# A change to a kernel

A Trainium2 kernel in raw Bass. Each change is traced through the code before it is run; then its result is given, and at the end why.

## The inputs

From the reference program:

~~~python
kernel_name = 'mk_adaln_d1_jaxref_r8_7e01bd'
~~~

The reference program's inputs, by name, type and shape:

~~~text
L0_attn_x: float32 [16, 256, 256]
L0_attn_w_qkv: float32 [768, 256]
L0_attn_b_qkv: float32 [768]
L0_attn_w_o: float32 [256, 256]
L0_attn_b_o: float32 [256]
L0_ffn_router_w: float32 [8, 256]
L0_ffn_gate_w: float32 [8, 512, 256]
L0_ffn_up_w: float32 [8, 512, 256]
L0_ffn_down_w: float32 [8, 256, 512]
L0_c: float32 [16, 256]
L0_wmod: float32 [256, 1536]
~~~

## The kernel

This version passes the check below. Parts that the changes do not touch are left out, as marked.

~~~python
from contextlib import ExitStack
import concourse.bass as bass
from concourse import mybir
F32 = mybir.dt.float32
F16 = mybir.dt.float16
ALU = mybir.AluOpType
ACT = mybir.ActivationFunctionType
AX = mybir.AxisListType
P = 128
B, S, D = 16, 256, 256
H, HD = 16, 16
E, I = 8, 512
KD = D // P
TT = S // P
NT = B * TT
PAIRS = H // 2
GROUPS = H // 4
# ... lines 18 to 21 left out
WS = 256.0
# ... lines 23 to 25 left out
VW = 32
QB = S // VW
STACK = 3 * HD
EARLY = 2
LATE = E - EARLY
TB = 512
NB = B * S // TB
BT = TB // P
IJ = I // P
CHUNKS = EARLY * IJ
# ... lines 36 to 39 left out
class Batch:
    def __init__(self, half, par):
        self.half, self.par = half, par
        self.n = 2 * half + par
    def at(self, d):
        p = self.par + d
        return Batch(self.half + p // 2, p % 2)
    @property
    def real(self):
        return not isinstance(self.n, int) or 0 <= self.n < B
def wait(engine, sem, value):
    if isinstance(value, int) and value <= 0:
        return
    engine.wait_ge(sem, value)
def adaln_block(nc, x, wqkv_t, bqkv_p, wo_t, b_o, router_t, gate_t, up_t, down_t, c_t, wmod, out):
    with ExitStack() as ctx:
        def sb(name, shape, dt=F32):
            return ctx.enter_context(nc.sbuf_tensor(name, shape, dt))
# ... lines 58 to 65 left out
        wq_h = sb("wq_h", [P, KD, 3 * D], F16)
# ... lines 67 to 79 left out
        halfpow = sb("halfpow", [P, TT])
        eps = sb("eps", [P, TT])
        xa = sb("xa", [P, 2, TT, D])
        xr = sb("xr", [P, 2, TT, D])
        qst = sb("qst", [P, 2, PAIRS, S], F16)
        kst = sb("kst", [P, 2, PAIRS, S], F16)
        vx = sb("vx", [P, 2, TT, H, VW])
        prob = sb("prob", [P, 2, 4, TT, S])
        bn1 = sb("bn1", [P, TT, 6])
        parts1 = sb("parts1", [P, TT, 4])
# ... lines 90 to 101 stand in the diff
        hl = sb("hl", [P, KD, S], F16)
        q32 = sb("q32", [P, KD, S])
        qh = sb("qh", [P, KD, S], F16)
        ql = sb("ql", [P, KD, S], F16)
# ... lines 106 to 110 left out
        tq = sb("tq", [P, GROUPS, QB, VW])
        rec = sb("rec", [P, GROUPS, QB])
        at = sb("at", [P, KD, QB, 2 * HD])
# ... lines 114 to 125 left out
        before = sb("before", [P, TT, E, E])
        ties = sb("ties", [P, TT, E, E])
        cum = sb("cum", [P, TT, E])
        gate_s, gate_m = xn2[0:B, :, :], h2T[0:B, :, :]
# ... lines 130 to 146 left out
        gb_bc = at[:, :, :, :].rearrange("p k q c -> p k (q c)")
        x1l = tq[:, :, :, :].rearrange("p g q c -> p g (q c)")
# ... lines 149 to 157 left out
        wq32 = accf[:, o_qkv:o_wo].rearrange("p (k n) -> p k n", k=KD)
# ... lines 159 to 164 left out
        staged_dn = staged[:, 2 * KD * I:STAGED]
        q_d = nc.dram_tensor("q_scratch", [2, 2, D, S], F16, kind="Internal").ap()
        k_d = nc.dram_tensor("k_scratch", [2, 2, D, S], F16, kind="Internal").ap()
        x1_d = nc.dram_tensor("residual", [B, S, D], F32, kind="Internal").ap()
# ... lines 169 to 179 stand in the diff
            y_done acc_ready gb_in fin_mul fin_add out_done
            gue_done the_ready sge_ready hfe_ready hideh_ready hidel_ready ye_done x1f_in last_in last_mul last_add""".split()
        s = {n: sem(n) for n in names}
        x_in = [sem(f"x_in{p}") for p in range(2)]
        stack_in = [sem(f"stack_in{p}") for p in range(2)]
        xr_in = [sem(f"xr_in{p}") for p in range(2)]
        x1_out = [sem(f"x1_out{p}") for p in range(2)]
        nm_in = [sem(f"nm_in{p}") for p in range(2)]
# ... lines 188 to 194 stand in the diff
            for n in range(-3, 4):
                if n in between:
                    between[n]()
                iteration(Batch(n // 2, n % 2))
            with engine.Fori(2, (B - 2) // 2) as half:
                iteration(Batch(half, 0))
                iteration(Batch(half, 1))
            for n in range(B - 2, B + 2):
                if n in between:
                    between[n]()
                iteration(Batch(n // 2, n % 2))
# ... lines 206 to 220 left out
        def _(sp):
            def load_x(m):
                wait(sp, s["xn1_ready"], TT * (m.n - 1))
                sp.dma_start(xa[:, m.par, :, :],
                             x[bass.ds(m.n, 1)].rearrange("a (t p) d -> p (a t) d", p=P)).then_inc(x_in[m.par], 16)
# ... lines 226 to 230 left out
            sp.dma_start(wq32, wqkv_t.rearrange("(k p) n -> p k n", p=P)).then_inc(s["wqkv_in"], 16)
            sp.dma_start(wmod32[:, :, 2 * D:6 * D], wmod_rows[:, :, 2 * D:6 * D]).then_inc(s["wmod_rest_in"], 16)
            sp.dma_start(wo32, wo_t.rearrange("(k p) n -> p k n", p=P)).then_inc(s["wo_in"], 16)
            by_quadrant = wo_t.rearrange("(k l i d) n -> l i d k n", l=2, i=4, d=HD)
            for l in range(2):
                for i in range(4):
                    row = VW * i + HD * l
                    sp.dma_start(wop32[row:row + HD, :, :], by_quadrant[l, i]).then_inc(s["wop_in"], 16)
# ... lines 239 to 246 left out
            def store_gates():
                wait(sp, s["gates_ready"], 2)
# ... lines 249 to 252 left out
            def iteration(c):
                n, o, ahead = c.at(1), c.at(-1), c.at(2)
                if ahead.real and not (isinstance(ahead.n, int) and ahead.n == 0):
                    load_x(ahead)
                if n.real:
                    wait(sp, stack_in[n.par], 12 * 16 * n.half)
                    wait(sp, s["qh_ready"], n.n + 1)
                    wait(sp, s["ql_ready"], n.n + 1)
                    for part, src in enumerate((qh, ql)):
                        sp.dma_start(q_d[n.par, part].rearrange("(k p) s -> p k s", p=P), src[:, :, :]).then_inc(s["scr_written"], 16)
# ... lines 263 to 271 left out
                if n.real:
                    wait(sp, s["kh_ready"], n.n + 1)
                    wait(sp, s["kl_ready"], n.n + 1)
                    for part, src in enumerate((kh, kl)):
                        sp.dma_start(k_d[n.par, part].rearrange("(k p) s -> p k s", p=P), src[:, :, :]).then_inc(s["scr_written"], 16)
                    wait(sp, s["scr_written"], 64 * (n.n + 1))
                    wait(sp, s["scT_done"], PAIRS * n.n - PAIRS)
                    for odd in range(2):
                        for r, (qpart, kpart) in enumerate(((0, 0), (0, 1), (1, 0))):
                            row = 64 * odd + HD * r
                            for stack, scratch, part in ((qst, q_d, qpart), (kst, k_d, kpart)):
                                src = scratch[n.par, part].rearrange("(s o d) t -> o d s t", o=2, d=HD)[odd]
                                sp.dma_start(stack[row:row + HD, n.par, :, :], src).then_inc(stack_in[n.par], 16)
                if o.real:
                    wait(sp, s["x1_ready"], o.n + 1)
                    sp.dma_start(x1_d[bass.ds(o.n, 1)].rearrange("a (t p) d -> p (a t) d", p=P),
                                 xr[:, o.par, :, :]).then_inc(x1_out[o.par], 16)
                if c.real:
# ... lines 290 to 292 left out
                    sp.dma_start(ga_bc[:, :], gates_d[0, bass.ds(c.n, 1), :].rearrange("a d -> (a d)").partition_broadcast(P)).then_inc(s["ga_in"], 16)
# ... lines 294 to 299 left out
            run_stage_one(sp, iteration, {-1: load_first, 0: store_gates, 1: lambda: load_next(1), B - 2: lambda: load_next(2)})
# ... lines 301 to 323 left out
        def _(pool):
# ... lines 325 to 328 left out
            pool.memset(halfpow[:, :], -0.5).then_inc(s["pow_ready"], 1)
            pool.memset(eps[:, :], EPS).then_inc(s["pow_ready"], 1)
# ... lines 331 to 337 left out
            def clear_acc():
                pool.wait_ge(s["mod_done"], 3)
                pool.wait_ge(s["bov_done"], 1)
                pool.wait_ge(s["siluc_ready"], 1)
                pool.wait_ge(s["wsplit_h"], 3)
# ... lines 343 to 353 stand in the diff
                    pool.tensor_tensor(hid_el[:, i // IJ, i % IJ, :], hf_e[:, i % 2, :], hid_eh[:, i // IJ, i % IJ, :],
# ... lines 355 to 360 stand in the diff
                    pool.tensor_tensor(hl[:, :, :], hT[:, :, :], hh[:, :, :], ALU.subtract).then_inc(s["hl_ready"], 1)
                hidden_low(a, 0)
                hidden_low(a, 1)
                if n.real:
                    wait(pool, s["qh_ready"], n.n + 1)
                    pool.tensor_tensor(ql[:, :, :], q32[:, :, :], qh[:, :, :], ALU.subtract).then_inc(s["ql_ready"], 1)
                    wait(pool, s["kh_ready"], n.n + 1)
                    wait(pool, s["scr_written"], 64 * n.n)
                    pool.tensor_tensor(kl[:, :, :], k32[:, :, :], kh[:, :, :], ALU.subtract).then_inc(s["kl_ready"], 1)
                hidden_low(a, 2)
                if o.real:
                    wait(pool, s["ah_ready"], o.n + 1)
                    pool.tensor_tensor(al[:, :, :], aT[:, :, :], ah[:, :, :], ALU.subtract).then_inc(s["al_ready"], 1)
                hidden_low(a, 3)
                hidden_low(a, 4)
                if o.real:
                    wait(pool, s["proj_ready"], o.n + 1)
                    wait(pool, s["ga_in"], 16 * (o.n + 1))
                    pool.tensor_tensor(proj[:, :, :], proj[:, :, :], ga_bc[:, :].unsqueeze(1).to_broadcast([P, TT, D]),
                                       ALU.mult).then_inc(s["gated_ready"], 1)
                    wait(pool, s["gated_ready"], o.n + 1)
                    wait(pool, xr_in[o.par], 16 * (o.half + 1))
                    tile = xr[:, o.par, :, :]
# ... lines 384 to 394 stand in the diff
                pool.wait_ge(s["gb_in"], 16 * (blk + 1))
                wait(pool, s["out_done"], 16 * blk)
                for b in range(2):
                    pool.tensor_tensor(fin[:, TT * b:TT * (b + 1), :], acc[:, bass.ds(BT * blk + TT * b, TT), :],
                                       gb_bc[:, b, :].unsqueeze(1).to_broadcast([P, TT, D]), ALU.mult).then_inc(s["fin_mul"], 1)
                pool.wait_ge(s["x1f_in"], 16 * (blk + 1))
                pool.wait_ge(s["fin_mul"], 2 * (blk + 1))
                pool.tensor_tensor(fin, fin, x1f, ALU.add).then_inc(s["fin_add"], 1)
            finish(0)
            with pool.Fori(1, NB - 1) as blk:
                finish(blk)
        @block.scalar
# ... lines 407 to 418 stand in the diff
            def split_dn(place, e):
                act.wait_ge(s["dn_in"], 16 * (e + 1))
                act.activation(dn_h[:, place, :, :].rearrange("p j d -> p (j d)"), staged_dn, ACT.Copy, scale=WS).then_inc(s["wdn_h"], 1)
            def first_late(j):
                if j == 0:
                    act.wait_ge(s["gu_in"], 32 * (EARLY + 1))
                    act.wait_ge(s["gue_done"], CHUNKS * (B - 1) + IJ)
                split_gu(0, j)
            def tanh_piece(c, a, i):
                if a.real:
                    wait(act, s["gue_done"], CHUNKS * a.n + i + 1)
                    wait(act, s["sge_ready"], CHUNKS * a.n + i)
                    act.activation(th_e[:, :], bank[:, early_bank(c, i), 0:S], ACT.Tanh, scale=0.5 / GU_SCALE).then_inc(s["the_ready"], 1)
            def hidden_high(a, i):
                if a.real:
                    wait(act, s["hfe_ready"], CHUNKS * a.n + i + 1)
# ... lines 435 to 441 stand in the diff
                        wait(act, s["scT_done"], PAIRS * c.n + pair + 1)
                        if pair % 2 == 0:
                            wait(act, s["pv_done"], GROUPS * c.n + pair // 2 - 1)
                        r = 2 * (pair % 2)
                        act.activation(prob[:, pair // 2 % 2, r:r + 2, :, :].rearrange("p a b c -> p (a b c)"),
                                       bank[:, r:r + 2, :].rearrange("p a b -> p (a b)"),
                                       ACT.Exp, scale=1.0 / SS).then_inc(s["exp_done"], 1)
                if isinstance(c.n, int) and c.n == B + 1:
                    tanh_piece(c, a, 0)
                    for i in range(1, CHUNKS):
# ... lines 452 to 455 left out
                    hidden_high(a, CHUNKS - 1)
# ... lines 457 to 460 left out
                if n.real:
                    if isinstance(n.n, int) and n.n == 0:
                        act.wait_ge(s["modv_ready"], 2)
                        act.wait_ge(s["bias_s_ready"], 2)
                    wait(act, s["t1_done"], n.n + 1)
                    wait(act, s["hl_ready"], n.n)
                    modulated(hT, misc[0], 0, n.n, "hT_ready")
                    wait(act, s["hT_ready"], 2 * (n.n + 1))
                    wait(act, s["vp_done"], n.n)
                    act.activation(hh[:, :, :], hT[:, :, :], ACT.Copy).then_inc(s["hh_ready"], 1)
# ... lines 471 to 473 left out
                if n.real:
                    wait(act, s["qp_done"], n.n + 1)
                    wait(act, s["ql_ready"], n.n)
                    for m in range(2):
                        act.activation(q32[:, m, :], misc[1][:, m, :], ACT.Identity, scale=QS / GU_SCALE,
                                       bias=bias_s[:, m:m + 1]).then_inc(s["q32_ready"], 1)
                    wait(act, s["q32_ready"], 2 * (n.n + 1))
                    wait(act, s["scr_written"], 64 * n.n)
                    act.activation(qh[:, :, :], q32[:, :, :], ACT.Copy).then_inc(s["qh_ready"], 1)
                tanh_piece(c, a, 2)
                if n.real:
                    wait(act, s["kp_done"], n.n + 1)
                    wait(act, s["kl_ready"], n.n)
                    for m in range(2):
                        act.activation(k32[:, m, :], misc[0][:, m, :], ACT.Identity, scale=XS / GU_SCALE,
                                       bias=bias_s[:, 2 + m:3 + m]).then_inc(s["k32_ready"], 1)
                    wait(act, s["k32_ready"], 2 * (n.n + 1))
                    act.activation(kh[:, :, :], k32[:, :, :], ACT.Copy).then_inc(s["kh_ready"], 1)
                hidden_high(a, 2)
                tanh_piece(c, a, 3)
                if o.real:
                    wait(act, s["aT_ready"], o.n + 1)
                    wait(act, s["op_done"], o.n)
                    act.activation(ah[:, :, :], aT[:, :, :], ACT.Copy).then_inc(s["ah_ready"], 1)
                if n.real:
                    wait(act, s["vp_done"], n.n + 1)
                    wait(act, s["pv_done"], GROUPS * (n.n - 1))
                    if isinstance(n.n, int) and n.n < 2:
                        act.wait_ge(s["consts_ready"], 4)
                    for t in range(TT):
                        act.activation(vx[:, n.par, t, :, 0:HD], misc[0][:, t, :].rearrange("p (h d) -> p h d", h=H),
                                       ACT.Copy, scale=1.0 / GU_SCALE).then_inc(s["v_ready"], 1)
# ... lines 506 to 510 left out
                if isinstance(c.n, int) and c.n == 1:
                    split_early(1)
                exponentials(0)
                exponentials(1)
                tanh_piece(c, a, 6)
# ... lines 516 to 521 stand in the diff
                hidden_high(a, 7)
                if o.real:
                    if isinstance(o.n, int) and o.n == 0:
                        act.wait_ge(s["modv_ready"], 4)
                    wait(act, s["t2_done"], o.n + 1)
                    wait(act, s["h2l_ready"], o.n)
                    modulated(h2T, misc[1], 1, o.n, "h2T_ready")
                exponentials(6)
                if o.real:
                    wait(act, s["h2T_ready"], 2 * (o.n + 1))
                    act.activation(h2h[:, :, bass.ds(S * o.n, S)], h2T[:, :, :], ACT.Copy).then_inc(s["h2h_ready"], 1)
                exponentials(7)
                if o.real:
# ... lines 535 to 540 stand in the diff
                act.activation(wo_h[:, :, :], wop32, ACT.Copy, scale=WS).then_inc(s["wsplit_h"], 1)
                act.activation(wr_h[:, :, :], wr32, ACT.Copy, scale=WS).then_inc(s["wsplit_h"], 1)
            def split_early(e):
                act.wait_ge(s["gu_in"], 32 * (e + 1))
# ... lines 545 to 551 stand in the diff
                    wait(act, s["gu_done"], done + j + 1)
                    wait(act, s["sg_ready"], done + j - 1)
                    act.activation(th[j % 2], bank[:, 2 * (j % 2), :], ACT.Tanh, scale=0.5 / GU_SCALE).then_inc(s["th_ready"], 1)
                    wait(act, s["hf_ready"], done + j + 1)
                    act.activation(hid_h[:, par, j, :], hf[j % 2], ACT.Copy).then_inc(s["hidh_ready"], 1)
# ... lines 557 to 565 left out
        def _(dve):
            dve.wait_ge(s["tanhc_ready"], 1)
            dve.scalar_tensor_tensor(out=silu_c[:, :, :], in0=tanh_c[:, :, :], scalar=1.0, in1=c32,
                                     op0=ALU.add, op1=ALU.mult).then_inc(s["siluc_ready"], 1)
            def split_gu(place, count, j):
                dve.wait_ge(s["wgu_h"], count)
                dve.scalar_tensor_tensor(out=gu_l[:, place, j, :].rearrange("p (g m) -> p g m", g=2 * KD),
                                         in0=staged_gu[:, :, j * P:(j + 1) * P], scalar=WS,
                                         in1=gu_h[:, place, j, :].rearrange("p (g m) -> p g m", g=2 * KD),
                                         op0=ALU.mult, op1=ALU.subtract).then_inc(s["wgu_l"], 1)
            def split_dn(place, e):
                dve.wait_ge(s["wdn_h"], e + 1)
                dve.scalar_tensor_tensor(out=dn_l[:, place, :, :].rearrange("p j d -> p (j d)"), in0=staged_dn, scalar=WS,
                                         in1=dn_h[:, place, :, :].rearrange("p j d -> p (j d)"),
                                         op0=ALU.mult, op1=ALU.subtract).then_inc(s["wdn_l"], 1)
# ... lines 581 to 584 left out
            def modulation(norm):
# ... lines 586 to 588 left out
                dve.tensor_scalar(kept[:, 0, :], made[:, 0, :], XS / 2, None, ALU.mult).then_inc(s["modv_ready"], 1)
                dve.tensor_scalar(kept[:, 1, :], made[:, 1, :], XS / 2, XS, ALU.mult, ALU.add).then_inc(s["modv_ready"], 1)
            def modulation_and_weights():
                modulation(0)
                dve.wait_ge(s["bias_in"], 16)
                dve.tensor_copy(bvb[:, :, :], bias_p[:, 4:6].unsqueeze(2).to_broadcast([P, KD, P])).then_inc(s["bvb_ready"], 1)
                for first, scale in ((0, QS), (2, XS)):
                    dve.tensor_scalar(bias_s[:, first:first + 2], bias_p[:, first:first + 2], scale, None,
                                      ALU.mult).then_inc(s["bias_s_ready"], 1)
                split_weights(0, wq_l, wq32, wq_h)
            def split_weights(count, lo, full, hi):
                dve.wait_ge(s["wsplit_h"], count + 1)
                dve.scalar_tensor_tensor(out=lo[:, :, :], in0=full, scalar=WS, in1=hi[:, :, :],
                                         op0=ALU.mult, op1=ALU.subtract).then_inc(s["wsplit_l"], 1)
            def gates():
                dve.wait_ge(s["mod_done"], 3)
                rows = bank[0:B, 5, :].rearrange("b (g d) -> b g d", g=2)
                dve.tensor_scalar(gate_r[:, :, :], rows, 0.5, None, ALU.mult).then_inc(s["gr_ready"], 1)
                dve.wait_ge(s["gr_ready"], 1)
                dve.tensor_scalar(gate_s[:, :, :], gate_r[:, :, :], 0.0, 2.0, ALU.is_ge, ALU.mult).then_inc(s["gr_ready"], 1)
                dve.wait_ge(s["gr_ready"], 2)
                dve.scalar_tensor_tensor(out=gate_m[:, :, :], in0=gate_s[:, :, :], scalar=-1.0, in1=gate_r[:, :, :],
                                         op0=ALU.add, op1=ALU.mult).then_inc(s["gr_ready"], 1)
                dve.wait_ge(s["gr_ready"], 3)
                for g, scale in enumerate((1.0, 1.0 / WS)):
                    dve.tensor_scalar(gate_m[:, g, :], gate_m[:, g, :], GATE_MIN, scale, ALU.max, ALU.mult).then_inc(s["gr_ready"], 1)
                dve.wait_ge(s["gr_ready"], 5)
                for g in range(2):
                    dve.scalar_tensor_tensor(out=gate_r[:, g, :], in0=gate_s[:, g, :], scalar=-1.0, in1=gate_m[:, g, :],
                                             op0=ALU.add, op1=ALU.mult).then_inc(s["gates_ready"], 1)
# ... lines 619 to 621 left out
                dve.tensor_tensor(bo_bc[:, :], bank[:, 7, 0:D], bo_bc[:, :], ALU.add).then_inc(s["bov_ready"], 1)
            def statistics(stats, parts, mv, of, src, n):
                stats_sem, halves_sem, parts_sem, mv_sem = (s[f"{name}{of}_ready"] for name in ("st", "halves", "parts", "mv"))
                for t in range(TT):
                    dve.bn_stats(stats[:, t, :], src[:, t, :]).then_inc(stats_sem, 1)
                wait(dve, stats_sem, TT * (n + 1))
                even, odd = stats[:, :, 1:3], stats[:, :, 4:6]
                total, apart, apart2 = parts[:, :, 0:2], parts[:, :, 2], parts[:, :, 3]
# ... lines 630 to 643 stand in the diff
                dve.tensor_reduce(lmax[:, :], logits, AX.X, ALU.max).then_inc(s["lmax_ready"], 1)
                wait(dve, s["lmax_ready"], o.n + 1)
                dve.tensor_tensor(lsh[:, :, :], logits, lmax[:, :].unsqueeze(2).to_broadcast([P, TT, E]),
                                  ALU.subtract).then_inc(s["lsh_ready"], 1)
            mine = rp[:, :, :].unsqueeze(3).to_broadcast([P, TT, E, E])
            other = rp[:, :, :].unsqueeze(2).to_broadcast([P, TT, E, E])
            def route_sum(a):
                wait(dve, s["pexp_ready"], a.n + 1)
                dve.tensor_reduce(psum_r[:, :], pexp[:, :, :], AX.X, ALU.add).then_inc(s["rsum_ready"], 1)
                wait(dve, s["rsum_ready"], a.n + 1)
                dve.reciprocal(prec[:, :], psum_r[:, :]).then_inc(s["prec_ready"], 1)
            def route_probabilities(a):
                wait(dve, s["prec_ready"], a.n + 1)
                dve.tensor_tensor(rp[:, :, :], pexp[:, :, :], prec[:, :].unsqueeze(2).to_broadcast([P, TT, E]),
                                  ALU.mult).then_inc(s["rp_ready"], 1)
            def route_order(a):
# ... lines 660 to 663 left out
                dve.tensor_tensor(ties[:, :, :, :], ties[:, :, :, :], earlier[:, :, :].unsqueeze(1).to_broadcast([P, TT, E, E]),
                                  ALU.mult).then_inc(s["tied_ready"], 1)
            def route_join(a):
                wait(dve, s["before_ready"], a.n + 1)
                wait(dve, s["tied_ready"], a.n + 1)
                dve.tensor_tensor(before[:, :, :, :], before[:, :, :, :], ties[:, :, :, :], ALU.add).then_inc(s["joined_ready"], 1)
            def route_weigh(a):
                wait(dve, s["joined_ready"], a.n + 1)
                dve.tensor_tensor(ties[:, :, :, :], before[:, :, :, :], other, ALU.mult).then_inc(s["weighed_ready"], 1)
            def route_cumulate(a):
                wait(dve, s["weighed_ready"], a.n + 1)
                dve.tensor_reduce(cum[:, :, :], ties[:, :, :, :], AX.X, ALU.add).then_inc(s["cum_ready"], 1)
            def route_weights(a):
                wait(dve, s["cum_ready"], a.n + 1)
                dve.scalar_tensor_tensor(out=wts[:, bass.ds(TT * a.n, TT), :], in0=cum[:, :, :], scalar=TOP_P, in1=rp[:, :, :],
                                         op0=ALU.is_le, op1=ALU.mult).then_inc(s["w_ready"], 1)
            def gated_piece(c, a, i):
                if a.real:
                    wait(dve, s["the_ready"], CHUNKS * a.n + i + 1)
                    wait(dve, s["hfe_ready"], CHUNKS * a.n + i)
                    dve.scalar_tensor_tensor(out=sg_e[:, :], in0=th_e[:, :], scalar=1.0, in1=bank[:, early_bank(c, i), 0:S],
                                             op0=ALU.add, op1=ALU.mult).then_inc(s["sge_ready"], 1)
                    wait(dve, s["sge_ready"], CHUNKS * a.n + i + 1)
                    wait(dve, s["hidel_ready"], CHUNKS * a.n + i - 1)
                    dve.scalar_tensor_tensor(out=hf_e[:, i % 2, :], in0=sg_e[:, :], scalar=0.5 / GU_SCALE ** 2,
                                             in1=bank[:, early_bank(c, i), S:2 * S], op0=ALU.mult, op1=ALU.mult).then_inc(s["hfe_ready"], 1)
            def early_share(c, a, e):
                if a.real:
# ... lines 692 to 694 left out
                    for t in range(TT):
                        tile = acc[:, bass.ds(TT * a.n + t, 1), :].rearrange("p a d -> p (a d)")
                        dve.scalar_tensor_tensor(out=tile, in0=bank[:, down_bank(c, e), t * D:(t + 1) * D],
                                                 scalar=wts[:, bass.ds(TT * a.n + t, 1), e:e + 1].rearrange("p a b -> p (a b)"),
                                                 in1=tile, op0=ALU.mult, op1=ALU.add).then_inc(s["acc_ready"], 1)
            def iteration(c):
                n, o, a, m = c.at(1), c.at(-1), c.at(-2), c.at(2)
# ... lines 702 to 711 left out
                def turned(half):
                    if c.real:
                        wait(dve, s["pv_done"], GROUPS * c.n + 2 * (half + 1))
                        if half == 0:
                            wait(dve, s["at_ready"], KD * c.n)
                        dve.transpose(tq[:, 2 * half:2 * half + 2, :, :].rearrange("p g q c -> p (g q c)"), bank[:, 4, :]).then_inc(s["tq_ready"], 1)
                def first_late(j):
                    if isinstance(c.n, int) and c.n == B + 1:
                        split_gu(0, IJ * EARLY + j + 1, j)
                def route(*steps):
# ... lines 722 to 740 stand in the diff
                    dve.transpose(aT[:, :, :].rearrange("p k s -> p (k s)"), at[:, :, :, :].rearrange("p k q c -> p (k q c)")).then_inc(s["aT_ready"], 1)
                gated_piece(c, a, 1)
                maxima(c, 3)
                maxima(c, 4)
                gated_piece(c, a, 2)
                maxima(c, 5)
                route(route_order)
# ... lines 748 to 752 left out
                route(route_join)
                if c.real:
                    wait(dve, s["nmt_done"], c.n + 1)
                    wait(dve, nm_in[1 - c.par], 32 * (c.at(-1).half + 1))
                    dve.tensor_scalar(nm[:, :], bank[0:H, 7, 0:S], -1.0 / MAXK, None, ALU.mult).then_inc(s["nm_ready"], 1)
                if o.real:
                    if isinstance(o.n, int) and o.n == 0:
                        wait(dve, s["bov_ready"], 1)
                    wait(dve, s["op_done"], o.n + 1)
                    wait(dve, s["x1_ready"], o.n)
                    dve.scalar_tensor_tensor(out=proj[:, :, :], in0=bank[:, 6, :].rearrange("p (t d) -> p t d", t=TT),
                                             scalar=1.0 / GU_SCALE, in1=bo_bc[:, :].unsqueeze(1).to_broadcast([P, TT, D]),
                                             op0=ALU.mult, op1=ALU.add).then_inc(s["proj_ready"], 1)
# ... lines 766 to 776 stand in the diff
                    split_expert(1, 1)
                if o.real:
                    wait(dve, s["x1_ready"], o.n + 1)
                    statistics(bn2, parts2, mv2, 2, xr[:, o.par, :, :], o.n)
                gated_piece(c, a, 6)
                first_late(2)
# ... lines 783 to 800 stand in the diff
                                      ALU.subtract).then_inc(s["h2l_ready"], 1)
                if isinstance(c.n, int) and c.n == -1:
                    modulation(1)
                    gates()
# ... lines 805 to 808 left out
                if isinstance(c.n, int) and c.n == B + 1:
# ... lines 810 to 815 left out
            run_stage_one(dve, iteration, {-1: modulation_and_weights})
            def add_share(e, blk, t):
                done = BT * (NB * e + blk) + t
                wait(dve, s["y_done"], done + 1)
                tile = acc[:, bass.ds(BT * blk + t, 1), :].rearrange("p a d -> p (a d)")
                dve.scalar_tensor_tensor(out=tile, in0=bank[:, 4 + t, 0:D],
                                         scalar=wts[:, bass.ds(BT * blk + t, 1), bass.ds(EARLY + e, 1)].rearrange("p a b -> p (a b)"),
                                         in1=tile, op0=ALU.mult, op1=ALU.add).then_inc(s["acc_ready"], 1)
            def step(e, blk, par, before, refill_gu=False, refill_dn=False):
                done = IJ * (NB * e + blk)
                for j in range(IJ):
                    wait(dve, s["th_ready"], done + j + 1)
                    dve.scalar_tensor_tensor(out=sg[j % 2], in0=th[j % 2], scalar=1.0, in1=bank[:, 2 * (j % 2), :],
                                             op0=ALU.add, op1=ALU.mult).then_inc(s["sg_ready"], 1)
                    wait(dve, s["sg_ready"], done + j + 1)
                    dve.scalar_tensor_tensor(out=hf[j % 2], in0=sg[j % 2], scalar=0.5 / GU_SCALE ** 2,
                                             in1=bank[:, 2 * (j % 2) + 1, :], op0=ALU.mult, op1=ALU.mult).then_inc(s["hf_ready"], 1)
                    wait(dve, s["hidh_ready"], done + j + 1)
                    dve.tensor_tensor(hid_l[:, par, j, :], hf[j % 2], hid_h[:, par, j, :], ALU.subtract).then_inc(s["hidl_ready"], 1)
# ... lines 835 to 842 left out
            def drain(e, blk, par):
                dve.wait_ge(s["last_in"], 32)
                for t in range(BT):
# ... lines 846 to 848 left out
                    dve.tensor_tensor(tile, tile, gbl[:, t // TT, :], ALU.mult).then_inc(s["last_mul"], 1)
                    wait(dve, s["last_mul"], t + 1)
                    dve.tensor_tensor(tile, tile, x1l[:, t, :], ALU.add).then_inc(s["last_add"], 1)
            run_stage_two(dve, step, drain)
        @block.tensor
        def _(pe):
# ... lines 855 to 886 left out
            def iteration(c):
                n, o, a = c.at(1), c.at(-1), c.at(-2)
                def gate_up_piece(i):
                    if a.real:
                        e, j = i // IJ, i % IJ
                        wait(pe, s["wgu_l"], i + 1)
                        if i == 0:
# ... lines 894 to 900 stand in the diff
                            wait(pe, s["acc_ready"], CLEARED + TT * EARLY * a.n)
                        tokens = bass.ds(S * a.n, S)
                        for g in range(2):
                            mm = product(bank[:, early_bank(c, i), g * S:(g + 1) * S],
# ... lines 905 to 908 left out
                def early_down(e, t):
                    if a.real:
                        if t == 0:
                            wait(pe, s["wdn_l"], e + 1)
                            wait(pe, s["hidel_ready"], CHUNKS * a.n + IJ * (e + 1))
                            if not c.real:
                                wait(pe, s["tq_ready"], 2 * B)
                            elif e > 0 and o.real:
                                wait(pe, s["h2T_ready"], 2 * (o.n + 1))
# ... lines 918 to 924 left out
                def scores(c, pair):
                    if not c.real:
                        return
                    if pair == 0:
                        wait(pe, stack_in[c.par], 12 * 16 * (c.half + 1))
# ... lines 930 to 933 left out
                    for t in range(TT):
                        for odd in range(2):
                            rows = slice(64 * odd, 64 * odd + STACK)
# ... lines 937 to 940 left out
                def scores_transposed(pair):
                    if not c.real:
                        return
                    if pair == 0:
                        wait(pe, nm_in[c.par], 32 * (c.half + 1))
# ... lines 946 to 949 left out
                    for t in range(TT):
                        for odd in range(2):
                            rows = slice(64 * odd, 64 * odd + STACK + 1)
# ... lines 953 to 956 left out
                def weighted_values(group):
                    if not c.real:
                        return
                    wait(pe, s["exp_done"], PAIRS * c.n + 2 * (group + 1))
                    if group == 0:
# ... lines 962 to 967 stand in the diff
                                           vx[:, c.par, t, 4 * group + i, :], prob[:, group % 2, i, t, :],
                                           start=(t == 0), stop=(t == TT - 1), skip_group_check=True,
                                           tile_position=(0, VW * i))
                    mm.then_inc(s["pv_done"], 1)
                def transpose_tiles(which, src, done):
                    for k in range(KD):
                        for t in range(TT):
                            mm = pe.transpose(bank[:, which, k * S + t * P:k * S + (t + 1) * P], src[:, t, k * P:(k + 1) * P], ident[:, :])
                    mm.then_inc(s[done], 1)
                def ln1_transposed():
                    if n.real:
                        if isinstance(c.n, int) and c.n < 2:
                            wait(pe, s["v_ready"], TT * n.n)
                        wait(pe, s["lsh_ready"], c.n - 1)
                        wait(pe, s["xn1_ready"], TT * (n.n + 1))
                        transpose_tiles(6, xn1, "t1_done")
                def bank_seven_free():
                    if n.real:
                        wait(pe, s["q32_ready"], 2 * n.n)
                        if isinstance(n.n, int) and n.n == 1:
                            wait(pe, s["bov_ready"], 1)
                    if o.real:
                        wait(pe, s["nm_ready"], o.n + 1)
                        wait(pe, s["h2T_ready"], 2 * o.n)
                        if c.at(-3).real:
                            wait(pe, s["acc_ready"], CLEARED + TT * EARLY * (c.n - 2))
                def q_or_k(which):
                    if n.real:
                        done, piece = (("qp_done", 0), ("kp_done", 2))[which]
                        wait(pe, s["hh_ready"], n.n + 1)
                        wait(pe, s["hl_ready"], n.n + 1)
                        if isinstance(n.n, int) and n.n == 0:
# ... lines 1000 to 1002 left out
                        else:
                            wait(pe, s["hT_ready"], 2 * (n.n + 1))
                        for m in range(2):
                            cols = slice((piece + m) * P, (piece + m + 1) * P)
                            mm = product(bank[:, 7 - which, m * S:(m + 1) * S],
                                         lambda k: (wq_h[:, k, cols], wq_l[:, k, cols]),
                                         lambda k: (hh[:, k, :], hl[:, k, :]), KD)
                        mm.then_inc(s[done], 1)
                def v():
                    if n.real:
                        wait(pe, s["k32_ready"], 2 * (n.n + 1))
                        for t in range(TT):
                            mm = product(bank[:, 6, t * D:(t + 1) * D],
                                         lambda k: (hh[:, k, t * P:(t + 1) * P], hl[:, k, t * P:(t + 1) * P]),
                                         lambda k: (wq_h[:, k, 2 * D:3 * D], wq_l[:, k, 2 * D:3 * D]), KD)
# ... lines 1018 to 1051 left out
                        transpose_tiles(7, xn2, "t2_done")
# ... lines 1053 to 1118 left out
            def gate_up(e, blk, j, first):
                done = IJ * (NB * e + blk)
# ... lines 1121 to 1130 left out
            def down(e, blk, par, t):
                done = BT * (NB * e + blk)
# ... lines 1133 to 1180 left out
~~~

## The check

Each version is built for the chip and then run in the instruction-level simulator with its race detector on. The run must end, and the outputs must be finite and agree with the reference within bounds. A version can fail by a data race, a semaphore race, a deadlock, NaN or inf, wrong values, a read of memory that it has not written, or a refusal by the build. The simulator fills memory that was never written with NaN and refuses most reads of bytes that still belong to an earlier tile.

## Change 1, to the kernel above

~~~diff
--- before.py
+++ after.py
@@ -90,12 +90,14 @@
         mv1 = sb("mv1", [P, TT, 2])
         ve1 = sb("ve1", [P, TT])
         rs1 = sb("rs1", [P, TT])
+        nb1 = sb("nb1", [P, TT])
         xn1 = sb("xn1", [P, TT, D])
         bn2 = sb("bn2", [P, TT, 6])
         parts2 = sb("parts2", [P, TT, 4])
         mv2 = sb("mv2", [P, TT, 2])
         ve2 = sb("ve2", [P, TT])
         rs2 = sb("rs2", [P, TT])
+        nb2 = sb("nb2", [P, TT])
         xn2 = sb("xn2", [P, TT, D])
         hT = sb("hT", [P, KD, S])
         hh = sb("hh", [P, KD, S], F16)
@@ -169,11 +171,11 @@
         gates_d = nc.dram_tensor("gates_scratch", [2, B, D], F32, kind="Internal").ap()
         names = """c_in wmod_in wmod_rest_in wqkv_in wo_in wop_in bias_in bo_in bias_s_ready ident_ready tanhc_ready siluc_ready mod_done
             modv_ready gr_ready gates_ready gates_out wsplit_h wsplit_l consts_ready pow_ready
-            ga_in scr_written st1_ready halves1_ready parts1_ready mv1_ready ve1_ready rs1_ready xn1_ready t1_done hT_ready hh_ready hl_ready
+            ga_in scr_written st1_ready halves1_ready parts1_ready mv1_ready ve1_ready rs1_ready nb1_ready xn1_ready t1_done hT_ready hh_ready hl_ready
             qp_done q32_ready qh_ready ql_ready kp_done k32_ready kh_ready kl_ready vp_done v_ready
             sc_done max_done nmt_done nm_ready scT_done exp_done pv_done tq_ready rec_ready at_ready
             bvb_ready bov_done bov_ready aT_ready ah_ready al_ready op_done proj_ready gated_ready x1_ready
-            st2_ready halves2_ready parts2_ready mv2_ready ve2_ready rs2_ready xn2_ready t2_done h2T_ready h2h_ready h2l_ready
+            st2_ready halves2_ready parts2_ready mv2_ready ve2_ready rs2_ready nb2_ready xn2_ready t2_done h2T_ready h2h_ready h2l_ready
             rt_done lmax_ready lsh_ready pexp_ready rsum_ready prec_ready rp_ready before_ready ties_ready
             tied_ready joined_ready weighed_ready cum_ready w_ready
             gu_in dn_in wgu_h wgu_l wdn_h wdn_l gu_done th_ready sg_ready hf_ready hidh_ready hidl_ready
@@ -188,7 +190,9 @@
         def passes(w_hi, w_lo, a_hi, a_lo):
             return ((w_hi, a_hi), (w_hi, a_lo), (w_lo, a_hi))
         def early_bank(c, i):
-            return 5 if c.real or i % 2 == 0 else 0
+            if c.real:
+                return 4 if i in (1, 3, 5) else 5
+            return 5 if i % 2 == 0 else 0
         def down_bank(c, e):
             return 7 if c.real else (4, 5)[e]
         def run_stage_one(engine, iteration, between={}):
@@ -343,11 +347,22 @@
                 pool.wait_ge(s["wsplit_l"], 3)
                 for q in range(CLEARED):
                     pool.memset(acc[:, q * NT // CLEARED:(q + 1) * NT // CLEARED, :].rearrange("p t d -> p (t d)"), 0.0).then_inc(s["acc_ready"], 1)
-            def inverse_deviation(mv, ve, rs, mv_sem, ve_sem, rs_sem, n):
-                pool.wait_ge(s[mv_sem], TT * (n + 1))
-                pool.tensor_tensor(ve[:, :], mv[:, :, 1], eps[:, :], ALU.add).then_inc(s[ve_sem], 1)
-                pool.wait_ge(s[ve_sem], n + 1)
-                pool.tensor_tensor(rs[:, :], ve[:, :], halfpow[:, :], ALU.pow).then_inc(s[rs_sem], 1)
+            def inverse_deviation(mv, ve, rs, nb, of, n):
+                mv_sem, ve_sem, rs_sem, nb_sem, xn_sem = (s[f"{name}{of}_ready"] for name in ("mv", "ve", "rs", "nb", "xn"))
+                pool.wait_ge(mv_sem, TT * (n + 1))
+                pool.tensor_tensor(ve[:, :], mv[:, :, 1], eps[:, :], ALU.add).then_inc(ve_sem, 1)
+                pool.wait_ge(ve_sem, n + 1)
+                wait(pool, xn_sem, TT * n)
+                pool.tensor_tensor(rs[:, :], ve[:, :], halfpow[:, :], ALU.pow).then_inc(rs_sem, 1)
+                pool.wait_ge(rs_sem, n + 1)
+                pool.tensor_tensor(nb[:, :], mv[:, :, 0], rs[:, :], ALU.mult).then_inc(nb_sem, 1)
+            def divided(o):
+                wait(pool, s["rec_ready"], o.n + 1)
+                wait(pool, s["aT_ready"], o.n)
+                for half in range(KD):
+                    groups = slice(2 * half, 2 * half + 2)
+                    pool.tensor_tensor(at[:, half, :, :].rearrange("p q (l d) -> p l q d", l=2), tq[:, groups, :, 0:HD],
+                                       rec[:, groups, :].unsqueeze(3).to_broadcast([P, 2, QB, HD]), ALU.mult).then_inc(s["at_ready"], 1)
             def hidden_low(a, i):
                 if a.real:
                     wait(pool, s["hideh_ready"], CHUNKS * a.n + i + 1)
@@ -355,6 +370,8 @@
                                        ALU.subtract).then_inc(s["hidel_ready"], 1)
             def iteration(c):
                 n, o, a, m = c.at(1), c.at(-1), c.at(-2), c.at(2)
+                if o.real:
+                    divided(o)
                 if n.real:
                     wait(pool, s["hh_ready"], n.n + 1)
                     wait(pool, s["vp_done"], n.n)
@@ -384,11 +401,11 @@
                     pool.tensor_tensor(tile, tile, proj[:, :, :], ALU.add).then_inc(s["x1_ready"], 1)
                 hidden_low(a, 5)
                 if o.real:
-                    inverse_deviation(mv2, ve2, rs2, "mv2_ready", "ve2_ready", "rs2_ready", o.n)
+                    inverse_deviation(mv2, ve2, rs2, nb2, 2, o.n)
                 hidden_low(a, 6)
+                hidden_low(a, 7)
                 if m.real:
-                    inverse_deviation(mv1, ve1, rs1, "mv1_ready", "ve1_ready", "rs1_ready", m.n)
-                hidden_low(a, 7)
+                    inverse_deviation(mv1, ve1, rs1, nb1, 1, m.n)
             run_stage_one(pool, iteration, {0: clear_acc})
             def finish(blk):
                 pool.wait_ge(s["acc_ready"], CLEARED + BT * (NB * (E - 1) + blk + 1))
@@ -407,12 +424,16 @@
         def _(act):
             act.wait_ge(s["c_in"], 16)
             act.activation(tanh_c[:, :, :], c32, ACT.Tanh, scale=0.5).then_inc(s["tanhc_ready"], 1)
-            act.wait_ge(s["wqkv_in"], 16)
-            act.activation(wq_h[:, :, :], wq32, ACT.Copy, scale=WS).then_inc(s["wsplit_h"], 1)
             def modulated(dst, src, norm, n, done):
                 for k in range(KD):
                     act.activation(dst[:, k, :], src[:, k, :], ACT.Identity, scale=modv[:, 2 * norm + 1, k, bass.ds(n, 1)],
                                    bias=modv[:, 2 * norm, k, bass.ds(n, 1)]).then_inc(s[done], 1)
+            def normalise(xn, rs, nb, of, src, n):
+                wait(act, s[f"nb{of}_ready"], n + 1)
+                wait(act, s[f"t{of}_done"], n)
+                for t in range(TT):
+                    act.activation(xn[:, t, :], src[:, t, :], ACT.Identity, scale=rs[:, t:t + 1],
+                                   bias=nb[:, t:t + 1]).then_inc(s[f"xn{of}_ready"], 1)
             def split_gu(place, j):
                 act.activation(gu_h[:, place, j, :].rearrange("p (g m) -> p g m", g=2 * KD), staged_gu[:, :, j * P:(j + 1) * P],
                                ACT.Copy, scale=WS).then_inc(s["wgu_h"], 1)
@@ -435,7 +456,7 @@
                     wait(act, s["ye_done"], TT * EARLY * a.n)
                     act.activation(hid_eh[:, i // IJ, i % IJ, :], hf_e[:, i % 2, :], ACT.Copy).then_inc(s["hideh_ready"], 1)
             def iteration(c):
-                n, o, a = c.at(1), c.at(-1), c.at(-2)
+                n, o, a, ahead = c.at(1), c.at(-1), c.at(-2), c.at(2)
                 misc = [bank[:, 6 + i, :].rearrange("p (k s) -> p k s", k=2) for i in range(2)]
                 def exponentials(pair):
                     if c.real:
@@ -516,6 +537,10 @@
                 exponentials(2)
                 hidden_high(a, 6)
                 exponentials(3)
+                if o.real:
+                    if isinstance(o.n, int) and o.n == 0:
+                        act.wait_ge(s["gates_ready"], 2)
+                    normalise(xn2, rs2, nb2, 2, xr[:, o.par, :, :], o.n)
                 exponentials(4)
                 tanh_piece(c, a, 7)
                 exponentials(5)
@@ -535,6 +560,11 @@
                     wait(act, s["lsh_ready"], o.n + 1)
                     wait(act, s["rp_ready"], o.n)
                     act.activation(pexp[:, :, :], lsh[:, :, :], ACT.Exp, scale=1.0 / GU_SCALE).then_inc(s["pexp_ready"], 1)
+                if ahead.real:
+                    normalise(xn1, rs1, nb1, 1, xa[:, ahead.par, :, :], ahead.n)
+            def split_qkv_weights():
+                act.wait_ge(s["wqkv_in"], 16)
+                act.activation(wq_h[:, :, :], wq32, ACT.Copy, scale=WS).then_inc(s["wsplit_h"], 1)
             def split_output_weights():
                 act.wait_ge(s["wop_in"], 8 * 16)
                 act.wait_ge(s["wo_in"], 32)
@@ -545,7 +575,7 @@
                 for j in range(IJ):
                     split_gu(e, j)
                 split_dn(e, e)
-            run_stage_one(act, iteration, {0: lambda: (split_output_weights(), split_early(0))})
+            run_stage_one(act, iteration, {-1: split_qkv_weights, 0: lambda: (split_output_weights(), split_early(0))})
             def step(e, blk, par, before, refill_gu=False, refill_dn=False):
                 done = IJ * (NB * e + blk)
                 for j in range(IJ):
@@ -630,14 +660,12 @@
                 dve.tensor_tensor(total, even, odd, ALU.add).then_inc(halves_sem, 1)
                 dve.tensor_tensor(apart, even[:, :, 0], odd[:, :, 0], ALU.subtract).then_inc(halves_sem, 1)
                 wait(dve, halves_sem, 2 * (n + 1))
+                wait(dve, s[f"nb{of}_ready"], n)
                 dve.scalar_tensor_tensor(out=apart2, in0=apart, scalar=0.25, in1=apart, op0=ALU.mult, op1=ALU.mult).then_inc(parts_sem, 1)
-                dve.tensor_scalar(mv[:, :, 0], total[:, :, 0], 0.5, None, ALU.mult).then_inc(mv_sem, 1)
+                dve.tensor_scalar(mv[:, :, 0], total[:, :, 0], -0.5, None, ALU.mult).then_inc(mv_sem, 1)
                 wait(dve, parts_sem, n + 1)
                 dve.scalar_tensor_tensor(out=mv[:, :, 1], in0=total[:, :, 1], scalar=1.0 / D, in1=apart2,
                                          op0=ALU.mult, op1=ALU.add).then_inc(mv_sem, 1)
-            def normalise(xn, mv, rs, done, src):
-                for t in range(TT):
-                    dve.tensor_scalar(xn[:, t, :], src[:, t, :], mv[:, t, 0:1], rs[:, t:t + 1], ALU.subtract, ALU.mult).then_inc(s[done], 1)
             def route_logits(o):
                 wait(dve, s["rt_done"], o.n + 1)
                 logits = bank[:, 6, 0:TT * E].rearrange("p (t e) -> p t e", t=TT)
@@ -722,19 +750,15 @@
                     if a.real:
                         for step in steps:
                             step(a)
+                if o.real:
+                    wait(dve, s["tq_ready"], 2 * (o.n + 1))
+                    wait(dve, s["at_ready"], KD * o.n)
+                    dve.reciprocal(rec[:, :, :], tq[:, :, :, HD]).then_inc(s["rec_ready"], 1)
                 route(route_sum)
                 gated_piece(c, a, 0)
                 route(route_probabilities)
                 maxima(c, 2)
                 if o.real:
-                    wait(dve, s["tq_ready"], 2 * (o.n + 1))
-                    dve.reciprocal(rec[:, :, :], tq[:, :, :, HD]).then_inc(s["rec_ready"], 1)
-                    wait(dve, s["rec_ready"], o.n + 1)
-                    wait(dve, s["aT_ready"], o.n)
-                    for half in range(KD):
-                        groups = slice(2 * half, 2 * half + 2)
-                        dve.tensor_tensor(at[:, half, :, :].rearrange("p q (l d) -> p l q d", l=2), tq[:, groups, :, 0:HD],
-                                          rec[:, groups, :].unsqueeze(3).to_broadcast([P, 2, QB, HD]), ALU.mult).then_inc(s["at_ready"], 1)
                     wait(dve, s["at_ready"], KD * (o.n + 1))
                     wait(dve, s["ah_ready"], o.n)
                     wait(dve, s["al_ready"], o.n)
@@ -766,11 +790,7 @@
                 route(route_weigh)
                 gated_piece(c, a, 5)
                 first_late(1)
-                route(route_cumulate)
-                if m.real:
-                    wait(dve, x_in[m.par], 16 * (m.half + 1))
-                    statistics(bn1, parts1, mv1, 1, xa[:, m.par, :, :], m.n)
-                route(route_weights)
+                route(route_cumulate, route_weights)
                 if c.real:
                     early_share(c, a, 0)
                 if isinstance(c.n, int) and c.n == 1:
@@ -783,18 +803,14 @@
                 if not c.real:
                     gated_piece(c, a, 7)
                     first_late(3)
-                if o.real:
-                    wait(dve, s["rs2_ready"], o.n + 1)
-                    normalise(xn2, mv2, rs2, "xn2_ready", xr[:, o.par, :, :])
                 if c.real:
                     gated_piece(c, a, 7)
                     turned(0)
                 else:
                     early_share(c, a, 0)
                 if m.real:
-                    wait(dve, s["rs1_ready"], m.n + 1)
-                    wait(dve, s["t1_done"], m.n)
-                    normalise(xn1, mv1, rs1, "xn1_ready", xa[:, m.par, :, :])
+                    wait(dve, x_in[m.par], 16 * (m.half + 1))
+                    statistics(bn1, parts1, mv1, 1, xa[:, m.par, :, :], m.n)
                 if o.real:
                     wait(dve, s["h2h_ready"], o.n + 1)
                     dve.tensor_tensor(h2l[:, :, bass.ds(S * o.n, S)], h2T[:, :, :], h2h[:, :, bass.ds(S * o.n, S)],
@@ -894,7 +910,10 @@
                             wait(pe, s["h2h_ready"], a.n + 1)
                             wait(pe, s["h2l_ready"], a.n + 1)
                         spare = early_bank(c, i) != 5
-                        wait(pe, s["hfe_ready"], CHUNKS * a.n + i - (0 if c.real or i == 0 else 1))
+                        if c.real and i == 1:
+                            wait(pe, s["tq_ready"], 2 * c.n)
+                        else:
+                            wait(pe, s["hfe_ready"], CHUNKS * a.n + i - (1 if 0 < i < 7 or not c.real and i > 0 else 0))
                         if spare:
                             wait(pe, s["exp_done"], PAIRS * B)
                         elif i == 0 and not o.real:
@@ -962,6 +981,8 @@
                         wait(pe, s["v_ready"], TT * (c.n + 1))
                     if group % 2 == 0:
                         wait(pe, s["tq_ready"], 2 * c.n + group // 2)
+                    if group == 0 and a.real:
+                        wait(pe, s["hfe_ready"], CHUNKS * a.n + 6)
                     for t in range(TT):
                         for i in range(4):
                             mm = pe.matmul(bank[VW * i:VW * (i + 1), 4, (group % 2) * S:(group % 2 + 1) * S],
~~~

### Trace

1. Hunks in order.
- SBUF: `nb1`, `nb2`, each `[P, TT]`, 8 bytes per partition.
- Names: semaphores `nb1_ready`, `nb2_ready`.
- `early_bank`: for real c, pieces 1, 3, 5 use bank 4, the others bank 5; for unreal c, 5 or 0 as before.
- Pool: `inverse_deviation` also makes `nb = mv0 * rs`; new `divided` writes `at` from `tq` and `rec`.
- Pool iteration: `divided(o)` comes first; `hidden_low(a, 7)` moves ahead of the norm-1 work.
- ACT: the `wq_h` split leaves the prologue; new `normalise` writes `xn1`/`xn2`; `ahead` is added; norm 2 sits between `exponentials(3)` and `(4)`, norm 1 at the end; `split_qkv_weights` runs at -1.
- DVE: `statistics` waits on `nb` and negates the mean; its `normalise` is removed; `rec` moves to an earlier place; the `at` product is removed; statistics 1 moves late.
- PE: the waits of `gate_up_piece` change; `weighted_values` gains an `hfe_ready` wait.

2. The sign of the normalisation. `mv[:, :, 0]` is total * -0.5, so it is -mean. Then nb = -mean * rs, and ACT computes rs*x + nb = (x - mean)*rs. The variance uses `apart` and total[1], neither negated. The values are as before.

3. Who protects `mv`, `rs` and `nb`? For n = 0 the waits for 0 are skipped. For n = 1, DVE waits `nb_ready` >= 1 before it rewrites `mv`, which covers both Pool reads. Pool rewrites `rs` after `wait(pool, xn_sem, TT * n)` = 2, when ACT has finished reading `rs` and `nb`. `nb` is written after that same wait on the same sequencer, and after `rs_sem` >= n+1. Each increment sits on the producing instruction. These accesses are ordered.

4. `xn1` is rewritten after `t1_done` >= n, and `xn2` after `t2_done` >= n. `xn2` aliases `gate_s`; the last DVE reads of `gate_s` carry `gates_ready`, and ACT takes `act.wait_ge(s["gates_ready"], 2)` at o.n = 0. `xa` is reloaded after `xn1_ready` >= 2*(m.n-1), that is, after batch m.n-2 was normalised, whose statistics came earlier through `nb`. The code that guards the `xr` reload is left out of the print.

5. `divided`. DVE waits `tq_ready` >= 2*(o.n+1) and `at_ready` >= 2*o.n, then writes `rec`. Pool waits `rec_ready` >= o.n+1, so `tq` is complete as well. `turned(0)` waits `at_ready` >= 2*c.n before it overwrites `tq`. `at` is overwritten after `aT_ready` >= o.n. All operands are in SBUF, so the rule that GpSimd cannot touch PSUM is kept, and at most three free dimensions are used.

6. Startup. At c = -3 nothing of norm 1 is real (m = -1). At c = -2, m.n = 0: DVE runs statistics, Pool raises `nb1_ready` to 1 and ACT raises `xn1_ready` to 2. Before c = -1, ACT splits `wq_h` (`wsplit_h` = 1) and DVE's `split_weights(0, ...)` waits for exactly that. At c = -1, m.n = 1: Pool makes `nb1` inside iteration(-1), ahead of `clear_acc`, while ACT reaches `split_output_weights` after it. So `clear_acc`, needing `wsplit_h` >= 3, does not block ACT. No cycle shows here.

7. Batches c = 0 and 1. a.n is -2 and -1, so `gate_up_piece` and `gated_piece` do nothing. At c = 1, o.n = 0, the norm-2 chain is DVE statistics 2, Pool, then ACT between `exponentials(3)` and `(4)`. DVE reaches statistics 2 after the projection and x1, which need nothing from `exponentials(4)` in the printed lines. Several PE lines are left out.

8. First real piece: c.n = 2, a.n = 0, c.real and a.real both true. For i = 0: `early_bank` is 5, `spare` is False, and the wait on `hfe_ready` is for 0, which is skipped. For i = 1: `early_bank(c, 1)` is now 4. The line `spare = early_bank(c, i) != 5` therefore gives True. The new branch `wait(pe, s["tq_ready"], 2 * c.n)` asks for 4, which batches 0 and 1 supply.

9. The unchanged lines follow: `if spare:` then `wait(pe, s["exp_done"], PAIRS * B)`. PAIRS = 8 and B = 16, so PE waits for `exp_done` >= 128. Before the change, real c always gave bank 5, so this wait was met only in the tail, where every exponential had been issued.

10. Can `exp_done` reach 128 while PE stands there? ACT raises it once per pair, 8 per real batch. After batches 0 and 1 it is 16; with all of batch 2 it would be 24. Each exponential first waits `scT_done` >= PAIRS*c.n + pair + 1, raised by PE alone. Batch 3's scores come only in PE's next iteration. PE's one instruction stream is stopped at this wait, so at most 24 of 128 can arrive, wherever in the iteration the piece stands.

11. Does any later path escape? Pieces 3 and 5 have the same form. For c = 15, 120 come from earlier batches and 8 from its own, so only there could the count be met at all. Inside `Fori`, `real` is also True and the constant 128 remains. The stop at c = 2 comes before all of these.

12. The others stop behind it: DVE's `gated_piece(c, a, 1)` needs `the_ready` 2, ACT's tanh of piece 1 needs `gue_done` 2, and Pool's `hidden_low(a, 1)` needs `hideh_ready` 2. None of them can raise `exp_done` to 128.

13. Remaining place: the sharing of bank 4. `weighted_values(0)` waits `hfe_ready` >= 8*a.n + 6, which covers DVE's reads of pieces 1, 3 and 5, and piece 1 waits for both `tq` transposes of the previous batch. Piece 3 waits `hfe_ready` >= 2, so the earlier bank-4 piece has been read. The bank sharing looks guarded, but execution never gets through it.

14. Weighing: the hand-over of norm, `at` and weights is ordered in the printed lines. The `spare` test, now true for real batches, makes PE wait at c.n = 2 for exponentials of batches whose scores PE has yet to issue. That holds on every schedule and is met before outputs exist. The forecast is a hang at piece 1 of batch 0's early expert.

Verdict before the run: it deadlocks (chance of passing: 3 in 100).

### Result

The version deadlocked.

~~~text
DeadlockException: Deadlock detected!
simulate(): machine quiescent with 39 timeline(s) still parked — deadlock:
  core 0 I-1233: parked on SemWait { wait: SyncWait { sync_type: semaphore, id: 209, ant_name: Some("gue_done"), wait_mode: sem_ge_imm, wait_value: Some(2), wait_reg: None }, receive_overhead_ns: 4 }
  core 0 I-170: parked on SemWait { wait: SyncWait { sync_type: semaphore, id: 137, ant_name: Some("qh_ready"), wait_mode: sem_ge_imm, wait_value: Some(4), wait_reg: None }, receive_overhead_ns: 0 }
  core 0 I-2704: parked on SemWait { wait: SyncWait { sync_type: semaphore, id: 210, ant_name: Some("the_ready"), wait_mode: sem_ge_imm, wait_value: Some(2), wait_reg: None }, receive_overhead_ns: 11 }
  core 0 I-5218: parked on SemWait { wait: SyncWait { sync_type: semaphore, id: 150, ant_name: Some("exp_done"), wait_mode: sem_ge_imm, wait_value: Some(128), wait_reg: None }, receive_overhead_ns: 29 }
~~~

## Trying a fix

Steps 8 to 10 found this fault: the `exp_done` wait for 128 is the tail guard, taken because bank 4 also satisfies `spare`. The parked waits `gue_done` 2 and `the_ready` 2 follow step 12. Naming bank 0 restores the guard's meaning; no printed line repeats the slip.

~~~diff
--- before.py
+++ after.py
@@ -910,5 +910,5 @@
                             wait(pe, s["h2h_ready"], a.n + 1)
                             wait(pe, s["h2l_ready"], a.n + 1)
-                        spare = early_bank(c, i) != 5
+                        spare = early_bank(c, i) == 0
                         if c.real and i == 1:
                             wait(pe, s["tq_ready"], 2 * c.n)
~~~

Real batches no longer take the 128 wait, while tail pieces in bank 0 keep it. Bank 4 is guarded by `tq_ready` before piece 1, by `hfe_ready` before pieces 3 and 5, and again before `weighted_values(0)`. The risk is the left-out order of the calls on PE: values issued before piece 5 would deadlock on `hfe_ready`. Another hidden race in the moved norm work also stays possible. A pass is more likely than not. Chance of passing: 77 in 100.

The patched version passed the check.

The run confirms that nothing behind the 128 wait deadlocks or races in the simulator, the forecast's doubt about `weighted_values(0)` included; the patched version was not run on a chip. The patch cures the fault: real batches skip the tail's wait, and bank 0 keeps it. It gives up no part of the change. The old test with `and not c.real` added would select the same pieces.

## Why change 1 failed

A test on a helper's result must still mean the same once the helper can return a new value. The rule comes from the code: the unchanged line `spare = early_bank(c, i) != 5` had stood for the tail's bank 0.

In the passing kernel a real c always gave bank 5, so `spare` was false there. A chip would hang as well: the Trainium skill, in "Debugging Trainium Hangs", names unsatisfiable semaphore waits as a cause.

The trace in hindsight. Steps 8 to 10 decided it, and their counts hold on recounting, as do the 2s of step 12. Step 10's "Batch 3's scores come only in PE's next iteration" rested on left-out calls, since `scores` takes its batch as an argument; the count stands anyway, because `exponentials` waits on `scT_done`, and `scores_transposed`, whose increment is left out but whose printed waits name only c, serves the current c. The patched version's pass settles what steps 3 to 7 and 13 left open, the hand-over of `mv`, `rs`, `nb` and `at` and the sharing of bank 4, as far as the simulator goes. The trace named no second fault, and the run showed none.

To carry over. When a helper that picks a bank gains a new value, find every test on its result, here `!= 5`, and recount the waits that this test now selects inside the main loop.
